# A change to a kernel

A Trainium2 kernel in Tile. Each change is traced through the code before it is run; then its result is given, and at the end why.

## The inputs

From the reference program:

~~~python
kernel_name = 'mk_hybrid_d1_jaxref_r8_9efacc'
def setup_inputs(seed: int=0):
    np.random.seed(seed)
    _w = jnp.asarray
    def _L0_attn_a_setup():
        import jax, jax.numpy as jnp
        import numpy as np
        DIM = 128
        NUM_HEADS = 16
        NUM_GROUPS = 8
        def grouped_linear(x, w, b):
            B, N, Cin = x.shape
            G = w.shape[0]
            xg = x.reshape(B, N, G, Cin // G)
            out = jnp.einsum('bngi,gio->bngo', xg, w)
            out = out.reshape(B, N, -1)
            if b is not None:
                out = out + b
            return out
        key = jax.random.key(seed)
        k1, k2, k3, k4 = jax.random.split(key, 4)
        G = NUM_GROUPS
        x = jax.random.normal(k1, (2, 256, DIM), dtype=jnp.float32)
        w_qkv = jax.random.normal(k2, (G, DIM // G, 3 * DIM // G), dtype=jnp.float32) * (DIM // G) ** (-0.5)
        w_proj = jax.random.normal(k3, (G, DIM // G, DIM // G), dtype=jnp.float32) * (DIM // G) ** (-0.5)
        b_proj = jax.random.normal(k4, (DIM,), dtype=jnp.float32) * 0.02
        return {'x': x, 'w_qkv': w_qkv, 'w_proj': w_proj, 'b_proj': b_proj}
    _L0_attn_a_in = _L0_attn_a_setup()
    def _L0_attn_b_setup():
        import jax, jax.numpy as jnp
        import numpy as np
        NUM_HEADS = 16
        EPS = float(jnp.finfo(jnp.float32).eps)
        def rms_norm(x, w):
            ms = jnp.mean(x * x, axis=-1, keepdims=True)
            return x * jax.lax.rsqrt(ms + EPS) * w
        key = jax.random.key(seed)
        k = jax.random.split(key, 5)
        B, N, D = (4, 256, 128)
        Dh = D // NUM_HEADS
        return {'x': jax.random.normal(k[0], (B, N, D), dtype=jnp.float32), 'Wq': jax.random.normal(k[1], (D, D), dtype=jnp.float32) * 0.02, 'Wk': jax.random.normal(k[2], (D, D), dtype=jnp.float32) * 0.02, 'Wv': jax.random.normal(k[3], (D, D), dtype=jnp.float32) * 0.02, 'Wo': jax.random.normal(k[4], (D, D), dtype=jnp.float32) * 0.02, 'qn_w': jnp.ones((Dh,), dtype=jnp.float32), 'kn_w': jnp.ones((Dh,), dtype=jnp.float32)}
    _L0_attn_b_in = _L0_attn_b_setup()
    def _L0_ffn_setup():
        import jax, jax.numpy as jnp
        import numpy as np
        E = 16
        K = 4
        B, S, H, I = (4, 128, 128, 256)
        key = jax.random.key(seed)
        k0, k1, k2, k3 = jax.random.split(key, 4)
        scale = 0.02
        return {'hidden_states': jax.random.normal(k0, (B, S, H), jnp.float32), 'router_w': jax.random.normal(k1, (H, E), jnp.float32) * scale, 'router_b': jnp.zeros((E,), jnp.float32), 'w1': jax.random.normal(k2, (E, H, I), jnp.float32) * scale, 'b1': jnp.zeros((E, I), jnp.float32), 'w2': jax.random.normal(k3, (E, I, H), jnp.float32) * scale, 'b2': jnp.zeros((E, H), jnp.float32)}
    _L0_ffn_in = _L0_ffn_setup()
    _d = {'L0_attn_a_x': _L0_attn_a_in['x'], 'L0_attn_a_w_qkv': _L0_attn_a_in['w_qkv'], 'L0_attn_a_w_proj': _L0_attn_a_in['w_proj'], 'L0_attn_a_b_proj': _L0_attn_a_in['b_proj'], 'L0_attn_b_Wq': _L0_attn_b_in['Wq'], 'L0_attn_b_Wk': _L0_attn_b_in['Wk'], 'L0_attn_b_Wv': _L0_attn_b_in['Wv'], 'L0_attn_b_Wo': _L0_attn_b_in['Wo'], 'L0_attn_b_qn_w': _L0_attn_b_in['qn_w'], 'L0_attn_b_kn_w': _L0_attn_b_in['kn_w'], 'L0_ffn_router_w': _L0_ffn_in['router_w'], 'L0_ffn_router_b': _L0_ffn_in['router_b'], 'L0_ffn_w1': _L0_ffn_in['w1'], 'L0_ffn_b1': _L0_ffn_in['b1'], 'L0_ffn_w2': _L0_ffn_in['w2'], 'L0_ffn_b2': _L0_ffn_in['b2']}
    _x0 = _d['L0_attn_a_x']
    _d['L0_attn_a_x'] = jax.random.normal(jax.random.fold_in(jax.random.key(seed), 1), (8, 256, 128), dtype=_x0.dtype)
    del _x0
    return _d
~~~

## The kernel

This version passes the check below. Parts that the changes do not touch are left out, as marked.

~~~python
from contextlib import ExitStack
import concourse.bass as bass
import concourse.tile as tile
from concourse import mybir
from concourse.masks import make_identity, make_upper_triangular
from concourse._compat import with_exitstack
F32 = mybir.dt.float32
BF16 = mybir.dt.bfloat16
I32 = mybir.dt.int32
AF = mybir.ActivationFunctionType
ALU = mybir.AluOpType
AX = mybir.AxisListType
P = 128
LN_EPS = 1e-5
RMS_EPS = 1.1920928955078125e-07
TOPK = 4
DEN_MIN = 1e-15
DEN_MAX = 1e15
CAP = 320
# ... lines 20 to 41 left out
):
    nc = tc.nc
    B, N, C = x_in.shape
    G, CG, _ = w_qkv.shape
    E, _, I = w1.shape
    D = qn_w.shape[0]
    H = C // D
    NT = B * N // P
    TB = N // P
    NI = I // P
    SH = B // 2
    S = D + 1
    W = 32
    R = 9 * D
    NH = 2
    TPH = NT // NH
    HP = P // 2
    ZR = 4
    RJ = CAP // HP
# ... lines 61 to 66 stand in the diff
    LOW = -3.0e38
    SCALE = D ** (-0.5)
    assert C == P and TB == 2 and I == 2 * P
    const = ctx.enter_context(tc.tile_pool(name="const", bufs=1))
    work = ctx.enter_context(tc.tile_pool(name="work", bufs=2))
    dram = ctx.enter_context(tc.tile_pool(name="dram", bufs=2, space=bass.MemoryType.DRAM))
    psum = ctx.enter_context(tc.tile_pool(name="psum", bufs=2, space=bass.MemoryType.PSUM))
    def ps_big(name):
        return psum.tile([P, 2, 512], F32, tag="big", name=name)
    def ps_acc(name):
# ... lines 77 to 91 stand in the diff
    xf = x_in.rearrange("b n c -> (b n) c").rearrange("(t p) c -> p t c", p=P)
    of = out.rearrange("b n c -> (b n) c").rearrange("(t p) c -> p t c", p=P)
    x_sb = const.tile([P, NT, C], F32, name="x_sb")
    def load_x(b0, b1_):
        ts = slice(b0 * TB, b1_ * TB)
        nc.sync.dma_start(x_sb[:, ts, :], xf[:, ts, :])
    OG = 3 * C // G
# ... lines 99 to 115 left out
    ident = const.tile([P, P], F32, name="ident")
    make_identity(nc, ident)
# ... lines 118 to 120 left out
    def block_weights():
        w = work.tile([P, G, OG], F32, tag="xs", name="wqkv_a", bufs=3)
        for dst, o0, o1 in ((w, 0, OG), (wo_a.rearrange("p (g o) -> p g o", g=G), OG, OG + CG)):
            n = o1 - o0
            nc.vector.tensor_tensor(
                dst,
                wg[:, o0:o1].unsqueeze(1).to_broadcast([P, G, n]),
                blocks.unsqueeze(2).to_broadcast([P, G, n]),
                ALU.mult,
# ... lines 130 to 136 left out
    for i in range(NV):
        v = const.tile([P, TB, VW], F32, name=f"vst{i}")
        nc.gpsimd.memset(v, 0.0)
        ones = v[:, :, 0 : H * W].rearrange("p t (h w) -> p t h w", w=W)
        nc.gpsimd.memset(ones[:, :, :, S + D : S + D + 1], 1.0)
        vst.append(v)
    bp_bc = const.tile([P, C], F32, name="bp_bc")
# ... lines 144 to 150 stand in the diff
    loaded = [[] for _ in range(NH)]
    def after(ins, others):
        for o in others:
            tc.add_manual_dep(
                ins.ins,
                o.ins.name,
                mybir.DependencyInfo(mybir.DependencyClass.Sync, mybir.DependencyReason.DATA),
                reason="rows by index",
            )
# ... lines 160 to 164 left out
    nc.gpsimd.iota(first_i, pattern=[[-CAP, E]], base=TOP, channel_multiplier=0)
    first = const.tile([P, E], F32, name="first")
    nc.gpsimd.tensor_copy(first, first_i)
    spare_i = const.tile([P, TPH, TOPK], I32, name="spare_i")
    nc.gpsimd.iota(
        spare_i,
        pattern=[[-P * TOPK, TPH], [-1, TOPK]],
        base=TOP - E * CAP,
        channel_multiplier=-TOPK,
    )
    limit = const.tile([P, TOPK], F32, name="limit")
    for c, rows in enumerate(LIMITS):
        nc.gpsimd.memset(limit[:, c : c + 1], float(TOP - rows + 1))
    spare = const.tile([P, TPH, TOPK], F32, name="spare")
# ... lines 179 to 188 left out
    raw = []
    pace = []
    def paced(ins):
        after(ins, pace[-1:])
        return ins
    def clear_rows(i, j, n):
# ... lines 195 to 201 stand in the diff
        raw.append(w)
        nc.sync.dma_start(w[: E * NI, 4, :], b1.rearrange("e (n i) -> (e n) i", i=P))
        for i, wi in enumerate((Wq, Wk, Wv, Wo)):
            nc.sync.dma_start(w[:, i, :], wi)
    def load_router():
        nc.sync.dma_start(rw_sb, router_w)
        nc.sync.dma_start(rb_bc, router_b.partition_broadcast(P))
    def load_b2():
        b2p = b2.rearrange("(r a) c -> a r c", a=2)
        for a in range(2):
            nc.sync.dma_start(
                b2_bc[a * HP : (a + 1) * HP], b2p[a : a + 1].to_broadcast((HP, NPAIR, C))
            )
    def load_norms(d0, d1):
        for d in range(d0, d1):
            for i, w in enumerate((qn_w, kn_w)):
                nc.sync.dma_start(
                    wn[d * H : (d + 1) * H, i : i + 1],
                    w[d : d + 1].unsqueeze(1).to_broadcast((H, 1)),
                )
    def load_experts(r):
        paced(nc.sync.dma_start(w1_sb[r], w1[2 * r : 2 * r + 2].rearrange("e h i -> h e i")))
# ... lines 224 to 226 left out
    def transpose_weights():
        w = raw.pop()
        pt = ps_tr("pt_b1")
        nc.tensor.transpose(pt[:, : E * NI], w[: E * NI, 4, :], ident[: E * NI, : E * NI])
        nc.vector.tensor_copy(b1T, pt[:, : E * NI])
        pt = ps_tr("pt_w")
        for i in range(4):
            nc.tensor.transpose(pt[:, i * C : (i + 1) * C], w[:, i, :], ident)
# ... lines 235 to 238 left out
        nc.vector.tensor_copy(wqkv_b[:, 2 * C :], pt[:, 2 * C : 3 * C])
        nc.vector.tensor_copy(wo_b, pt[:, 3 * C :])
    def centre_weights():
        pm = ps_tr("pt_m")
        nc.tensor.matmul(pm[:, : 3 * C], means, wqkv_b, start=True, stop=True)
        nc.vector.tensor_tensor(wqkv_b, wqkv_b, pm[:, : 3 * C], ALU.subtract)
# ... lines 245 to 251 stand in the diff
    for lg in logits:
        nc.gpsimd.memset(lg, LOW)
    mv = [const.tile([P, NT, 2], F32, name=f"mv{i}") for i in range(2)]
    rstd = [const.tile([P, NT, 1], F32, name=f"rstd{i}") for i in range(2)]
    def ln_stats(k, t):
        st = work.tile([P, 6], F32, tag="st", name="st", bufs=4)
        nc.vector.bn_stats(st, x_sb[:, t, :])
        nc.vector.bn_aggr(mv[k % 2][:, t, :], st)
    def newton(y, v, t):
        nc.vector.tensor_tensor(t, v, y, ALU.mult)
        nc.vector.scalar_tensor_tensor(t, t, -0.5, y, ALU.mult, ALU.mult)
        nc.vector.scalar_tensor_tensor(y, t, 1.5, y, ALU.add, ALU.mult)
    def rsqrt(dst, v, name):
        t = work.tile(list(v.shape), F32, tag="rs_t" + name, name="rs_t", bufs=1)
        ti, di = t.bitcast(I32), dst.bitcast(I32)
        nc.vector.tensor_scalar(ti, v.bitcast(I32), 1, None, ALU.logical_shift_right)
        nc.vector.tensor_scalar(di, ti, -1, 0x5F3759DF, ALU.mult, ALU.add)
        for _ in range(3):
            newton(dst, v, t)
    def exp_rsqrt(dst, v, name):
        t = work.tile(list(v.shape), F32, tag="rs_t" + name, name="rs_t", bufs=1)
# ... lines 273 to 275 left out
    def ln_rstd(k, t0, t1, how):
        n = t1 - t0
        r = rstd[k % 2][:, t0:t1]
        v = work.tile([P, n, 1], F32, tag=f"rs_v{n}", name="rs_v", bufs=1)
        nc.vector.tensor_scalar(v, mv[k % 2][:, t0:t1, 1:2], LN_EPS, None, ALU.add)
        how(r, v, f"l{n}")
    def logs_and_exps():
        nc.scalar.preload_act_table_set("natural_log_exp_and_others")
    class Group:
# ... lines 285 to 296 stand in the diff
                ALU.subtract,
                ALU.mult,
            )
# ... lines 300 to 306 stand in the diff
        g.hT = hT
    def split2(g, w):
        s, pq = g.parts, g.pq
        r = work.tile([P, 2, N], F32, tag="rest", name="rest")
        if w is None:
            nc.vector.tensor_tensor(r, pq, s[:, :, 0, :], ALU.subtract)
        else:
            for i in range(2):
                nc.vector.scalar_tensor_tensor(
                    r[:, i, :], pq[:, i, :], w[:, i : i + 1], s[:, i, 0, :], ALU.mult, ALU.subtract
# ... lines 317 to 325 left out
    def stack_out(g):
        s = g.parts
        qd = dram.tile([3, P, N], BF16, tag="qd", name="qd", bufs=3)
        kd = dram.tile([5, P, N], BF16, tag="kd", name="kd", bufs=3)
# ... lines 330 to 333 left out
    def stack_in(g, parts=1):
        qd, kd = g.qkd
        g.qst = work.tile([P, H, N], BF16, tag="qst", name="qst")
        g.kst = work.tile([P, H, N], BF16, tag="kst", name="kst")
        n = H // parts
        two = nc.sync if parts == 1 else nc.scalar
        for h in range(0, H, n):
            for i in range(3):
                for q, to, of in ((two, g.qst, qd), (nc.sync, g.kst, kd[i : i + 3])):
                    q.dma_start(
                        to[i * 3 * D : (i + 1) * 3 * D, h : h + n],
                        of.rearrange("a (d h) n -> (a d) h n", d=D)[:, h : h + n],
                    )
    def cells(g):
        v = vst[g.t0 // TB % NV]
# ... lines 349 to 375 left out
    def add_bias(g):
        xs = x_sb[:, g.t0 : g.t1, :]
        nc.gpsimd.tensor_tensor(
            xs, xs, bp_bc.unsqueeze(1).to_broadcast([P, g.n, C]), ALU.add
# ... lines 380 to 384 left out
    def project_b1(g):
        g.sq = []
        g.qkv = work.tile([P, TB, 3 * C], F32, tag="qkv", name="qkv", bufs=3)
        for i in range(TB):
# ... lines 389 to 396 left out
            g.sq.append(sq)
    def squares_b(g):
        g.ss = work.tile([P, TB, 2, H], F32, tag="ss", name="ss")
        for i, sq in enumerate(g.sq):
            nc.vector.tensor_reduce(
                g.ss[:, i], sq.rearrange("p (n d h) -> p n h d", n=2, d=D), AX.X, ALU.add
            )
    def project_b2(k, g, how):
# ... lines 405 to 407 left out
        nc.vector.tensor_scalar(own, mv[k % 2][:, g.t0 : g.t1, 1:2], LN_EPS, None, ALU.add)
        eps = work.tile([P, g.n, 1], F32, tag=f"ne{g.n}", name="ne")
        nc.vector.tensor_scalar(eps, own, RMS_EPS, None, ALU.mult)
        nc.vector.scalar_tensor_tensor(
# ... lines 412 to 414 left out
            eps.to_broadcast([P, g.n, 2 * H]),
            ALU.mult,
            ALU.add,
        )
        how(n.r, n.v, f"n{g.n}")
    def project_b3(g):
        g.v, to = cells(g)
        for i in range(TB):
# ... lines 423 to 425 left out
            nc.vector.tensor_tensor(a, a, r.unsqueeze(2).to_broadcast([P, 2, D, H]), ALU.mult)
            nc.vector.tensor_scalar(
# ... lines 428 to 431 left out
                ALU.mult,
            )
    def project_b4(g):
        pq = ps_tr("pt_qk")[:, : 2 * N].rearrange("p (i n) -> p i n", i=2)
        s = work.tile([P, 2, 3, N], BF16, tag="split", name="qk_parts", bufs=3)
        for i in range(2):
            for t in range(TB):
                nc.tensor.transpose(
                    pq[:, i, t * P : (t + 1) * P], g.qkv[:, t, i * C : (i + 1) * C], ident
# ... lines 441 to 445 left out
    def at(n, f, *args):
        hooks.setdefault(n, []).append(lambda: f(*args))
    def late(n, f, *args):
        lates.setdefault(n, []).append(lambda: f(*args))
# ... lines 450 to 452 left out
    def attention(which, w_out, groups, k_next, base):
        batches = [(b, hf, jj) for b in range(B) for hf in range(2) for jj in range(2)]
        exs, accs = {}, {}
        def scores(n):
            b, hf, jj = batches[n]
            kst, qst = groups[b].kst, groups[b].qst
            exs[n] = []
            for u in range(2):
                ps = ps_big("ps_st")
                for hh in range(2):
                    h = (hf * 4 + 2 * u + hh) * 2 + jj
                    for c in range(TB):
                        nc.tensor.matmul(
                            ps[:, hh, c * N : (c + 1) * N],
                            kst[0:R, h, c * P : (c + 1) * P],
# ... lines 468 to 471 left out
                ex = work.tile([P, 2, TB, N], F32, tag="ex", name="ex", bufs=4)
                pace.append(
                    nc.scalar.activation(
                        ex, ps.rearrange("p h (c n) -> p h c n", c=TB), AF.Exp, scale=SCALE
                    )
                )
                exs[n].append(ex)
        def weigh(n):
# ... lines 480 to 483 left out
            ex = exs.pop(n)
            for c in range(TB):
                for i in range(4):
                    h = (hf * 4 + i) * 2 + jj
                    v0 = h * W + (0 if jj else S)
                    nc.tensor.matmul(
                        acc[32 * i : 32 * i + 32, hf * N : (hf + 1) * N],
                        groups[b].v[:, c, v0 : v0 + W],
                        ex[i // 2][:, i % 2, c, :],
# ... lines 493 to 495 left out
            if n % SEQ == SEQ - 1:
                av = work.tile([P, 2, N], F32, tag="av", name="av", bufs=1)
                nc.scalar.copy(av, accs.pop(b).rearrange("p (f n) -> p f n", f=2))
                accs[b, "av"] = av
        def finish2(b):
            av = accs.pop((b, "av"))
            pt = ps_tr("pt_o")
            for c in range(TB):
                for f in range(2):
                    nc.tensor.transpose(
                        pt[:, (c * 2 + f) * P : (c * 2 + f + 1) * P],
                        av[:, f, c * P : (c + 1) * P],
                        ident,
                    )
            accs[b, "pt"] = pt
        def weighed(b):
            pt = accs.pop((b, "pt"))
# ... lines 513 to 517 left out
            nc.vector.reciprocal(rd, a[:, :, :, D])
            o = work.tile([P, TB * C], F32, tag="o", name="o")
            nc.vector.tensor_tensor(
                o.rearrange("p (k j d) -> p k j d", j=2, d=D),
                a[:, :, :, 0:D],
                rd.unsqueeze(3).to_broadcast([P, TB * H // 2, 2, D]),
                ALU.mult,
            )
            accs[b, "o"] = o
        def finish3(b):
            o = accs.pop((b, "o"))
            pp = ps_tr("pp")
            for c in range(TB):
                nc.tensor.transpose(
                    pp[:, c * P : (c + 1) * P], o[:, c * C : (c + 1) * C], ident
# ... lines 533 to 536 left out
        def finish4(b):
            oT = accs.pop((b, "oT"))
# ... lines 539 to 548 left out
        def added(b):
            pp = accs.pop((b, "pp"))
            xs = x_sb[:, b * TB : (b + 1) * TB, :]
            nc.vector.tensor_tensor(
                xs, pp[:, : TB * C].rearrange("p (t c) -> p t c", c=C), xs, ALU.add
            )
            for c in range(TB):
                ln_stats(k_next, b * TB + c)
        for b in range(B):
            n = base + (b + 1) * SEQ + (0 if last_of_half(b) else 1)
            at(n, finish2, b)
            late(n, weighed, b)
            at(n + 1, finish3, b)
            at(n + 2, finish4, b)
            late(n + 2, added, b)
        return [(lambda n=n: scores(n), lambda n=n: weigh(n)) for n in range(len(batches))]
    def route1(g):
        ps = ps_tr("ps_lg")
        for i in range(g.n):
            nc.tensor.matmul(
                ps[:, i * E : (i + 1) * E],
# ... lines 570 to 574 left out
        g.lg = ps
    def chosen(g):
        ps = g.lg
# ... lines 578 to 580 left out
        nc.vector.tensor_tensor(
            lo,
            ps[:, : g.n * E].rearrange("p (t e) -> p t e", e=E),
            rb_bc.unsqueeze(1).to_broadcast([P, g.n, E]),
            ALU.add,
# ... lines 586 to 589 left out
        ex = work.tile([P, g.n, E], F32, tag=f"exl{g.n}", name="exl")
        nc.vector.tensor_tensor(ex, lo, top[:, :, 0:1].to_broadcast([P, g.n, E]), ALU.subtract)
        nc.vector.memset(top[:, :, TOPK:8], LOW)
        rest = work.tile([P, g.n, E + TOPK], F32, tag=f"rst{g.n}", name="rst")
        for i in range(g.n):
            nc.vector.match_replace(rest[:, i, :], top[:, i, :], lg[:, i, :], -LOW)
        mb = work.tile([P, g.n, E], BF16, tag=f"mb{g.n}", name="mb", bufs=4)
        nc.vector.tensor_scalar(mb, rest[:, :, 0:E], -LOW, None, ALU.is_equal)
        g.ex, g.mb = ex, mb
    def route2(g, earlier, exps):
        if exps:
            nc.scalar.activation(g.ex, g.ex, AF.Exp)
        else:
            nc.scalar.activation(g.ex, g.ex, AF.Tanh, scale=0.5)
            t = work.tile([P, g.n, E], F32, tag=f"exl1{g.n}", name="ex1", bufs=1)
            nc.vector.tensor_scalar(t, g.ex, -1.0, 1.0, ALU.mult, ALU.add)
            nc.vector.reciprocal(t, t)
            nc.vector.scalar_tensor_tensor(g.ex, g.ex, 1.0, t, ALU.add, ALU.mult)
        ps = ps_tr("ps_row")
        rows = ps[:, : g.n * E]
        nc.tensor.matmul(
            rows, tri, g.mb.rearrange("p t e -> p (t e)"), start=True, stop=False
        )
        before = [(o.mb[:, i], 0) for o in earlier for i in range(o.n)]
        before += [(g.mb[:, i], i + 1) for i in range(g.n - 1)]
        for n, (m, i) in enumerate(before):
            nc.tensor.matmul(
                rows[:, i * E :].rearrange("p (t e) -> p t e", e=E),
                all1,
                m.unsqueeze(1).to_broadcast([P, g.n - i, E]),
# ... lines 620 to 622 left out
        g.rows = rows
    def rows_of(f, g):
        hf = g.t0 // TPH
        r3 = g.rows.rearrange("p (t e) -> p t e", e=E)
        here = work.tile([P, g.n, E], F32, tag=f"here{g.n}", name="here")
        nc.vector.scalar_tensor_tensor(here, r3, float(CAP), g.mb, ALU.is_lt, ALU.mult)
        key = work.tile([P, g.n, E], F32, tag=f"key{g.n}", name="key")
        nc.vector.tensor_tensor(
            key, first.unsqueeze(1).to_broadcast([P, g.n, E]), r3, ALU.subtract
        )
        nc.vector.tensor_tensor(key, key, here, ALU.mult)
        top = work.tile([P, g.n, 8], F32, tag=f"top{g.n}", name="topr")
        for i in range(g.n):
            nc.vector.max(top[:, i, :], key[:, i, :])
        tk = top[:, :, 0:TOPK]
        t = g.t0 % TPH
        to = work.tile([P, g.n, TOPK], F32, tag=f"to{g.n}", name="to")
        nc.vector.tensor_tensor(to, tk, spare[:, t : t + g.n], ALU.max)
        nc.vector.tensor_scalar(
            dst[:, g.t0 : g.t1], to, -1.0, float(TOP), ALU.mult, ALU.add
        )
        if g.t1 % TPH == 0:
            nc.vector.tensor_tensor(here, r3, g.mb, ALU.add)
            nc.vector.tensor_reduce(
                most[:, f * NH + hf : f * NH + hf + 1],
                here.rearrange("p t e -> p (t e)"),
# ... lines 649 to 655 stand in the diff
        for i in range(g.n):
            for c in range(TOPK):
                ins = nc.gpsimd.indirect_dma_start(
                    out=sent[hf],
                    out_offset=bass.IndirectOffsetOnAxis(
                        ap=dst[:, g.t0 + i, c : c + 1], axis=0
                    ),
                    in_=g.h[:, i, :],
                    in_offset=None,
                )
                key = f"sent{f}{hf}"
                if scattered[hf]:
                    tc.declare_no_dep(ins.ins, group=key, reason="different rows")
# ... lines 669 to 700 stand in the diff
            after(ins, scattered[hf])
            loaded[hf].append(ins)
            if r == NPAIR - 1:
                scattered[hf].clear()
            xs[r] = x
        def turn(r, part):
            if part == 0:
                hs[r] = work.tile([P, 2, RJ, HP], F32, tag="hs", name="hs")
            x = xs[r]
# ... lines 710 to 722 stand in the diff
                turn(r + 1, a)
            ps = ps_big("ps_h")
            g = work.tile([P, NI, RJ, HP], F32, tag="ex", name="g", bufs=4)
            for n in range(NI):
                nc.tensor.matmul(
                    ps[:, n, :CAP],
                    w1_sb[r][:, a, n * P : (n + 1) * P],
                    hs[r][:, a].rearrange("p j q -> p (j q)"),
# ... lines 731 to 733 left out
            for n in range(NI):
                nc.scalar.activation(
                    g[:, n].rearrange("p j q -> p (j q)"),
                    ps[:, n, :CAP],
# ... lines 738 to 740 left out
            gs[e] = g
        def second(r, j0, j1):
            if j0 == 0:
                ys[r] = work.tile([P, RJ, C], F32, tag="ys", name="ys")
            acc = ps_acc("ps_y")
            for j in range(j0, j1):
                for n in range(NI):
                    for a in range(2):
                        nc.tensor.matmul(
                            acc[a * HP : (a + 1) * HP, (j - j0) * C : (j - j0 + 1) * C],
                            gs[2 * r + a][:, n, j, :],
                            w2_sb[r][:, a, n, :],
                            start=(n == 0),
                            stop=(n == NI - 1),
                        )
            nc.vector.tensor_tensor(
                ys[r][:, j0:j1, :],
                acc[:, : (j1 - j0) * C].rearrange("p (j c) -> p j c", c=C),
# ... lines 759 to 764 stand in the diff
                    made[hf][r * 2 * CAP : (r + 1) * 2 * CAP].rearrange("(p j) c -> p j c", j=RJ),
                    ys.pop(r),
                )
        def back(e):
            r, a = divmod(e, 2)
            if a:
                second(r, 0, JA)
                if r == NPAIR - 1:
                    second(r, JA, RJ)
            elif r:
                second(r - 1, JA, RJ)
        for r in range(NPAIR):
            at(base + (-4, -4, -3)[r] if r < 3 else base + 2 * r - 6, load, r)
# ... lines 778 to 811 stand in the diff
    def in_attention(n):
        return n % (A + NH * E) < A - 1
    def rsqrt_at(n):
        return exp_rsqrt if in_attention(n) else rsqrt
    def seq(b):
        return Group(b * TB, (b + 1) * TB)
    ga = [seq(b) for b in range(B)]
    gb = [seq(b) for b in range(B)]
    def routed(f):
        k = 2 * f + 1
        for hf in range(NH):
            earlier = []
            parts = ((0, 2), (2, 3), (3, 4)) if hf == 0 else ((0, 1), (1, 2), (2, 3), (3, 4))
            for b0, b1_ in parts:
                b0, b1_ = b0 + hf * SH, b1_ + hf * SH
                g = Group(b0 * TB, b1_ * TB)
                n = base[2 * f] + b1_ * SEQ + (3 if last_of_half(b1_ - 1) else 4)
                at(n, ln_rstd, k, g.t0, g.t1, rsqrt_at(n))
                at(n, ln_normalise, k, g, "r")
                n += 1 + (g.n > TB)
                at(n, ln_transpose, g)
                at(n + 1, route1, g)
# ... lines 834 to 839 stand in the diff
    def fetched(f, k_next):
        k = 2 * f + 1
        for hf in range(NH):
# ... lines 843 to 864 stand in the diff
                at(m + 3, project_b3, g)
                at(m + 4, project_b4, g)
                at(m + 5, split2, g, wn)
                at(m + 6, split3, g)
    def check():
        rd = rden.rearrange("p a t h -> p (a t h)")
        far = work.tile([P, 3], F32, tag="far", name="far", bufs=1)
        nc.vector.tensor_reduce(far[:, 0:1], rd, AX.X, ALU.max)
        nc.vector.tensor_reduce(far[:, 1:2], rd, AX.X, ALU.min)
        nc.vector.tensor_reduce(far[:, 2:3], most, AX.X, ALU.max)
# ... lines 875 to 877 left out
        nc.vector.tensor_scalar(bad[:, 2:3], far[:, 2:3], float(CAP), None, ALU.is_gt)
# ... lines 879 to 883 left out
        nc.vector.tensor_reduce(n_bad, pb[0:1, 0:3], AX.X, ALU.add)
        nc.vector.tensor_copy(flag, n_bad)
    def stats(t0, t1):
        for t in range(t0, t1):
            ln_stats(0, t)
    def start():
# ... lines 890 to 893 left out
        stats(one.t0, one.t1)
        ln_rstd(0, one.t0, one.t1, exp_rsqrt)
        ln_normalise(0, one, "p")
        ln_transpose(one)
        stats(two.t0, two.t1)
        add_bias(one)
        ln_rstd(0, two.t0, two.t1, exp_rsqrt)
# ... lines 901 to 913 left out
        stats(2 * TB, NT)
        ln_rstd(0, 2 * TB, NT, exp_rsqrt)
        ln_normalise(0, three, "p")
        add_bias(three)
    NZ = E * CAP // (P * ZR)
    for j in range(NZ):
        at(3 + j, clear_rows, 0, j, NZ)
        at(13 + j + j // 3, clear_rows, 1, j, NZ)
    at(2, load_router)
    at(14, load_weights)
    at(20, load_b2)
    at(18, transpose_weights)
    at(19, centre_weights)
    for r in range(NPAIR):
        at(24 + 5 * r // 2, load_experts, r)
    for d in range(D):
        at(A + 4 + d, load_norms, d, d + 1)
    for b in range(2, B):
        n = b * SEQ - 10
        if b > 2:
            at(n, ln_normalise, 0, ga[b], "p")
            at(n, add_bias, ga[b])
        n = max(n, -1)
        at(n + 1, ln_transpose, ga[b])
        at(n + 2, project_a1, ga[b])
        late(n + 2, values_a, ga[b])
        at(n + 3, split2, ga[b], None)
        at(n + 4, split3, ga[b])
# ... lines 942 to 946 left out
    for hf in range(NH):
        units += experts(0, hf, base[1] + hf * E)
    units += attention(1, wo_b, gb, 3, base[2])
    for hf in range(NH):
        units += experts(1, hf, base[3] + hf * E)
    at(base[3] + E, check)
# ... lines 953 to 991 left out
):
    nc = tc.nc
    B, N, C = x_in.shape
    G, CG, _ = w_qkv.shape
    E, _, I = w1.shape
    D = qn_w.shape[0]
    H = C // D
    TOPK = 4
    NT = B * N // P
    TB = N // P
    CH = 4
    NCH = NT // CH
    TCH = CH * P
    NI = I // P
    NG = H // 4
    S = D + 1
    CELL = 32
# ... lines 1009 to 1011 left out
    const = ctx.enter_context(tc.tile_pool(name="const", bufs=1))
    work = ctx.enter_context(tc.tile_pool(name="work", bufs=2))
    psum = ctx.enter_context(tc.tile_pool(name="psum", bufs=2, space=bass.MemoryType.PSUM))
    def ps_big(name):
        return psum.tile([P, 2, 512], F32, tag="big", name=name)
    def ps_acc(name):
        return psum.tile([P, 512], F32, tag="acc", name=name)
    def ps_tr(name):
        return psum.tile([P, 512], F32, tag="tr", name=name)
    xf = x_in.rearrange("b n c -> (b n) c").rearrange("(t p) c -> p t c", p=P)
    of = out.rearrange("b n c -> (b n) c").rearrange("(t p) c -> p t c", p=P)
    x_sb = const.tile([P, NT, C], F32, name="x_sb")
    for j in range(NCH):
        eng = nc.sync if j % 2 == 0 else nc.scalar
        eng.dma_start(x_sb[:, j * CH : (j + 1) * CH, :], xf[:, j * CH : (j + 1) * CH, :])
    ident = const.tile([P, P], F32, name="ident")
    make_identity(nc, ident)
# ... lines 1029 to 1036 left out
    qkv = const.tile([P, NT, WID], F32, name="qkv")
# ... lines 1038 to 1058 left out
    for q in range(4):
        es = slice(q * EQ, (q + 1) * EQ)
# ... lines 1061 to 1063 left out
    for i, w in enumerate((Wq, Wk, Wv, Wo)):
# ... lines 1065 to 1069 left out
    for i in range(4):
        nc.sync.dma_start(wn_q[32 * i : 32 * i + D, :], qn_w.unsqueeze(1))
        nc.scalar.dma_start(wn_k[32 * i : 32 * i + D, :], kn_w.unsqueeze(1))
# ... lines 1073 to 1075 left out
    def transpose_weights():
        pt = ps_tr("pt_b1")
        nc.tensor.transpose(pt[:, : E * NI], b1_n, ident[: E * NI, : E * NI])
        nc.vector.tensor_copy(b1T, pt[:, : E * NI])
        pt = ps_tr("pt_w")
        for i in range(4):
            nc.tensor.transpose(pt[:, i * C : (i + 1) * C], wb_n[:, i, :], ident)
        nc.vector.tensor_copy(wqkv_b, pt[:, : 3 * C])
        nc.vector.tensor_copy(wo_b, pt[:, 3 * C :])
    probs = const.tile([P, NT, E + TOPK], F32, name="probs")
    nc.vector.memset(probs, -1.0)
    mv = [const.tile([P, NT, 2], F32, name=f"mv{i}") for i in range(2)]
    n_ln = [0]
    def ln_stats(t):
        st = work.tile([P, 6], F32, tag="st", name="st", bufs=4)
        nc.vector.bn_stats(st, x_sb[:, t, :])
        nc.vector.bn_aggr(mv[n_ln[0] % 2][:, t, :], st)
    def ln_transposed(after_chunk):
        m = mv[n_ln[0] % 2]
        n_ln[0] += 1
        rstd = work.tile([P, NT, 1], F32, tag="rstd", name="rstd")
        hT = work.tile([P, NCH, TCH], F32, tag="hT", name="hT")
        for j in range(NCH):
            ts = slice(j * CH, (j + 1) * CH)
            nc.scalar.activation(rstd[:, ts], m[:, ts, 1:2], AF.Sqrt, bias=eps_ln)
            nc.vector.reciprocal(rstd[:, ts], rstd[:, ts])
        for j in range(NCH):
            pt = ps_tr("pt_h")
            for i in range(CH):
                t = j * CH + i
                h = work.tile([P, C], F32, tag="h", name="h", bufs=4)
                nc.vector.tensor_scalar(
                    h, x_sb[:, t, :], m[:, t, 0:1], rstd[:, t, :], ALU.subtract, ALU.mult
                )
                nc.tensor.transpose(pt[:, i * P : (i + 1) * P], h, ident)
# ... lines 1111 to 1117 left out
    def group(t, slot, g):
        c0 = 4 * g * CELL + slot * S
        return qkv[:, t, c0 : c0 + 4 * CELL]
    def attention(w_in, w_out, normed, bias):
        if normed:
            ss = work.tile([P, NT, 2, H], F32, tag="ss", name="ss", bufs=1)
        def project(j, hT):
            for i in range(CH):
# ... lines 1126 to 1130 left out
                src = pq[:, : 3 * C].rearrange("p (n h d) -> p n h d", n=3, d=D)
                nc.vector.tensor_copy(slots(t, 3), src)
                if normed:
                    sq = work.tile([P, 2, H, D], F32, tag="sq", name="sq")
                    nc.scalar.activation(sq, slots(t, 2), AF.Square)
                    nc.vector.tensor_reduce(ss[:, t], sq, AX.X, ALU.add)
            if normed:
                ts = slice(j * CH, (j + 1) * CH)
                nc.scalar.activation(ss[:, ts], ss[:, ts], AF.Sqrt, bias=eps_rms, scale=1.0 / D)
                nc.vector.reciprocal(ss[:, ts], ss[:, ts])
# ... lines 1141 to 1145 left out
            if bias is not None:
                xs = x_sb[:, j * CH : (j + 1) * CH, :]
# ... lines 1148 to 1182 left out
        def largest(b, u):
            qT, kT, _, _ = seqs[b]
            g, i0 = divmod(2 * u, 4)
            ps = ps_big("ps_s")
# ... lines 1187 to 1218 left out
        def weigh(b, u):
            _, kT, q2T, got = seqs[b]
            g, i0 = divmod(2 * u, 4)
            ps = ps_big("ps_st")
# ... lines 1223 to 1232 left out
            ex = work.tile([P, 2, TB, N], F32, tag="ex", name="ex", bufs=3)
# ... lines 1234 to 1293 left out
    def ffn(last):
# ... lines 1295 to 1319 left out
        sm = work.tile([P, NT, 1], F32, tag="sm", name="sm", bufs=1)
# ... lines 1321 to 1338 left out
        def begin(j):
# ... lines 1340 to 1344 left out
            rows = work.tile([P, E // 4, TCH], F32, tag="rows", name="rows")
# ... lines 1346 to 1350 left out
        def hidden(j, e):
            rows, _ = chunks[j]
# ... lines 1353 to 1355 left out
            ps = ps_big("ps_h")
# ... lines 1357 to 1372 left out
        def combine(j, e, g):
            acc = chunks[j][1]
            for n in range(NI):
                nc.tensor.matmul(
                    acc,
                    w2_sb[:, e, n, :],
                    g[:, n, :],
                    start=False,
                    stop=(e == E - 1 and n == NI - 1),
                )
        def end(j):
# ... lines 1384 to 1391 left out
            xs = x_sb[:, j * CH : (j + 1) * CH, :]
# ... lines 1393 to 1417 left out
def kernel_body(tc: tile.TileContext, *args):
    nc = tc.nc
    with tc.tile_pool(name="flag", bufs=1) as pool:
# ... lines 1421 to 1444 left out
def kernel(**inputs):
# ... lines 1446 to 1452 left out
    for name in _INS:
        a = _np.ascontiguousarray(inputs[name])
        arrays[f"in_{name}_dram"] = a
        args.append(nc.dram_tensor(f"in_{name}_dram", a.shape, _mybir.dt.from_np(a.dtype), kind="ExternalInput").ap())
    for i, (shape, dtype) in enumerate(_OUTS):
        dt = _mybir.dt.from_np(_np.dtype(dtype))
        args.append(nc.dram_tensor(f"out_{i}_dram", shape, dt, kind="ExternalOutput").ap())
# ... lines 1460 to 1464 left out
~~~

## The check

Each version is built for the chip and then run in the instruction-level simulator with its race detector on. The run must end, and the outputs must be finite and agree with the reference within bounds. A version can fail by a data race, a semaphore race, a deadlock, NaN or inf, wrong values, a read of memory that it has not written, or a refusal by the build. The simulator fills memory that was never written with NaN and refuses most reads of bytes that still belong to an earlier tile. Tile gives a tile its slot at its first write; tiles of one tag take their slots in the order in which the code first writes them, while other ready work may be reordered; a deadlock over slots is found when the kernel is built.

## Change 1, to the kernel above

~~~diff
--- before.py
+++ after.py
@@ -61,6 +61,7 @@
     NPAIR = E // 2
     SPARE = TPH * P * TOPK
     ROWS = E * CAP + SPARE
+    RW = C + E
     TOP = 1 << 14
     EARLY = TOPK // 2
     LIMITS = [(E - 2) * CAP] * EARLY + [E * CAP] * (TOPK - EARLY)
@@ -77,15 +78,15 @@
         return psum.tile([P, 512], F32, tag="acc", name=name, bufs=1)
     def ps_tr(name):
         return psum.tile([P, 512], F32, tag="tr", name=name, bufs=3)
-    zero = const.tile([P, ZR, C], F32, name="zero")
+    zero = const.tile([P, ZR, RW], F32, name="zero")
     nc.gpsimd.memset(zero, 0.0)
     def warm(n):
         ps = ps_big("ps_warm")
         for _ in range(n):
             nc.tensor.matmul(
                 ps[:, 0, :],
-                zero[:, 0, :],
-                zero.rearrange("p r c -> p (r c)"),
+                zero[:, 0, :P],
+                zero.rearrange("p r c -> p (r c)")[:, :512],
                 start=True,
                 stop=True,
             )
@@ -144,7 +145,7 @@
     nc.gpsimd.dma_start(bp_bc, b_proj.partition_broadcast(P))
     rw_sb = const.tile([P, E], F32, name="rw_sb")
     rb_bc = const.tile([P, E], F32, name="rb_bc")
-    sent = [dram.tile([ROWS, C], F32, name=f"sent{i}", bufs=1) for i in range(NH)]
+    sent = [dram.tile([ROWS, RW], F32, name=f"sent{i}", bufs=1) for i in range(NH)]
     made = [dram.tile([E * CAP, C], F32, name=f"made{i}", bufs=1) for i in range(NH)]
     cleared = [[] for _ in range(NH)]
     scattered = [[] for _ in range(NH)]
@@ -195,7 +196,7 @@
         rows = sent[i][0 : E * CAP].rearrange("(q p m r) c -> q p m (r c)", p=P, q=n, r=ZR)
         z = zero.rearrange("p r c -> p (r c)").unsqueeze(1)
         cleared[i].append(
-            paced(nc.sync.dma_start(rows[j], z.to_broadcast([P, rows.shape[2], ZR * C])))
+            paced(nc.sync.dma_start(rows[j], z.to_broadcast([P, rows.shape[2], ZR * RW])))
         )
     def load_weights():
         w = work.tile([P, 5, C], F32, tag="xs", name="w_raw", bufs=3)
@@ -245,7 +246,6 @@
     rden = const.tile([P, 2, NT, H], F32, name="rden")
     dst = const.tile([P, NT, TOPK], I32, name="dst")
     src = const.tile([P, NT, TOPK], I32, name="src")
-    wgt = const.tile([P, NT, TOPK], F32, name="wgt")
     most = const.tile([P, 2 * NH], F32, name="most")
     logits = [const.tile([P, 4, E + TOPK], F32, name=f"logits{i}") for i in range(2)]
     n_lg = [0]
@@ -285,12 +285,12 @@
         def __init__(self, t0, t1):
             self.t0, self.t1, self.n = t0, t1, t1 - t0
     def ln_normalise(k, g, tag):
-        h = work.tile([P, g.n, C], F32, tag=f"h{tag}{g.n}", name="h")
+        h = work.tile([P, g.n, RW if tag == "r" else C], F32, tag=f"h{tag}{g.n}", name="h")
         g.h = h
         for i in range(g.n):
             t = g.t0 + i
             nc.vector.tensor_scalar(
-                h[:, i, :],
+                h[:, i, :C],
                 x_sb[:, t, :],
                 mv[k % 2][:, t, 0:1],
                 rstd[k % 2][:, t, :],
@@ -300,7 +300,7 @@
     def ln_transpose(g, rows=None):
         pt = ps_tr("pt_h")
         for i in range(g.n):
-            row = g.h[:, i, :] if rows is None else rows[:, g.t0 + i, :]
+            row = g.h[:, i, :C] if rows is None else rows[:, g.t0 + i, :]
             nc.tensor.transpose(pt[:, i * P : (i + 1) * P], row, ident)
         hT = work.tile([P, g.n * P], F32, tag=f"hT{g.n}", name="hT")
         nc.scalar.copy(hT, pt[:, : g.n * P])
@@ -649,7 +649,7 @@
                 AX.X,
                 ALU.max,
             )
-        g.key, g.tk = key, tk
+        g.tk = tk
     def send(f, g):
         hf = g.t0 // TPH
         before_all = list(loaded[hf] or cleared[hf])
@@ -669,32 +669,25 @@
                 tc.add_to_no_dep_group(key, ins.ins)
                 after(ins, before_all)
                 scattered[hf].append(ins)
+    def weights(g):
+        w = g.h[:, :, C:]
+        nc.vector.tensor_tensor(w, g.ex, g.mb, ALU.mult)
+        sm = work.tile([P, g.n, 1], F32, tag=f"sm{g.n}", name="sm")
+        nc.vector.tensor_reduce(sm, w, AX.X, ALU.add)
+        nc.vector.reciprocal(sm, sm)
+        nc.vector.tensor_tensor(w, w, sm.to_broadcast([P, g.n, E]), ALU.mult)
     def route3(g):
-        ts = slice(g.t0, g.t1)
         nc.vector.tensor_tensor(
             g.tk, g.tk, limit.unsqueeze(1).to_broadcast([P, g.n, TOPK]), ALU.max
         )
-        shape = [P, g.n, TOPK, E]
-        pick = work.tile(shape, F32, tag=f"pick{g.n}", name="pick", bufs=1)
-        nc.vector.tensor_tensor(
-            pick,
-            g.key.unsqueeze(2).to_broadcast(shape),
-            g.tk.unsqueeze(3).to_broadcast(shape),
-            ALU.is_equal,
+        nc.vector.tensor_scalar(
+            src[:, g.t0 : g.t1], g.tk, -1.0, float(TOP), ALU.mult, ALU.add
         )
-        nc.vector.tensor_tensor(pick, pick, g.ex.unsqueeze(2).to_broadcast(shape), ALU.mult)
-        w = wgt[:, ts]
-        nc.vector.tensor_reduce(w, pick, AX.X, ALU.add)
-        sm = work.tile([P, g.n, 1], F32, tag=f"sm{g.n}", name="sm")
-        nc.vector.tensor_reduce(sm, w, AX.X, ALU.add)
-        nc.vector.reciprocal(sm, sm)
-        nc.vector.tensor_tensor(w, w, sm.to_broadcast([P, g.n, TOPK]), ALU.mult)
-        nc.vector.tensor_scalar(src[:, ts], g.tk, -1.0, float(TOP), ALU.mult, ALU.add)
     def experts(f, hf, base):
-        xs, hs, gs, ys = {}, {}, {}, {}
+        xs, hs, gs, ys, ws = {}, {}, {}, {}, {}
         JA = 3
         def load(r):
-            x = work.tile([P, RJ, C], F32, tag="xs", name="xs", bufs=3)
+            x = work.tile([P, RJ, RW], F32, tag="xs", name="xs", bufs=3)
             ins = nc.sync.dma_start(
                 x, sent[hf][r * 2 * CAP : (r + 1) * 2 * CAP].rearrange("(p j) c -> p j c", j=RJ)
             )
@@ -710,13 +703,19 @@
             j0, j1 = ((0, JA), (JA, RJ))[part]
             pt = ps_tr("pt_x")
             for j in range(j0, j1):
-                nc.tensor.transpose(pt[:, (j - j0) * P : (j - j0 + 1) * P], x[:, j, :], ident)
+                nc.tensor.transpose(pt[:, (j - j0) * P : (j - j0 + 1) * P], x[:, j, :C], ident)
             nc.scalar.copy(
                 hs[r][:, :, j0:j1, :],
                 pt[:, : (j1 - j0) * P].rearrange("p (j a q) -> p a j q", a=2, q=HP),
             )
             if part == 1:
                 del xs[r]
+                w = work.tile([P, RJ, 1], F32, tag="ws", name="ws", bufs=3)
+                for a in range(2):
+                    ps = slice(a * HP, (a + 1) * HP)
+                    e = C + 2 * r + a
+                    nc.vector.tensor_copy(w[ps], x[ps, :, e : e + 1])
+                ws[r] = w
         def front(e):
             r, a = divmod(e, 2)
             if r + 1 < NPAIR:
@@ -759,6 +758,12 @@
                 b2_bc[:, r, :].unsqueeze(1).to_broadcast([P, j1 - j0, C]),
                 ALU.add,
             )
+            nc.vector.tensor_tensor(
+                ys[r][:, j0:j1, :],
+                ys[r][:, j0:j1, :],
+                ws[r][:, j0:j1].to_broadcast([P, j1 - j0, C]),
+                ALU.mult,
+            )
             if j1 == RJ:
                 del gs[2 * r], gs[2 * r + 1]
                 nc.scalar.dma_start(
@@ -778,34 +783,22 @@
         at(base - 2, turn, 0, 0)
         at(base - 2, turn, 0, 1)
         return [(lambda e=e: front(e), lambda e=e: back(e)) for e in range(E)]
-    yg = {}
-    many = []
-    def fetch(t, c0, c1, last=False):
-        if last:
-            i = t % 4
-            if i == 0:
-                many.append(work.tile([P, 4, TOPK, C], F32, tag="kst", name="yg4"))
-            yg[t] = many[-1][:, i]
-        elif c0 == 0:
-            yg[t] = work.tile([P, TOPK, C], F32, tag="yg", name="yg", bufs=4)
+    added_last = {}
+    def fetch(ts, c0, c1):
         for c in range(c0, c1):
-            nc.gpsimd.indirect_dma_start(
-                out=yg[t][:, c, :],
-                out_offset=None,
-                in_=made[t // TPH][0 : LIMITS[c]],
-                in_offset=bass.IndirectOffsetOnAxis(ap=src[:, t, c : c + 1], axis=0),
-            )
-    def combine(t, k_next):
-        y = yg.pop(t)
-        x = x_sb[:, t, :]
-        for c in range(TOPK):
-            nc.vector.scalar_tensor_tensor(
-                x, y[:, c, :], wgt[:, t, c : c + 1], x, ALU.mult, ALU.add
-            )
-        if k_next is not None:
-            ln_stats(k_next, t)
-        else:
-            nc.sync.dma_start(of[:, t, :], x)
+            for t in ts:
+                ins = nc.gpsimd.indirect_dma_start(
+                    out=x_sb[:, t, :],
+                    out_offset=None,
+                    in_=made[t // TPH][0 : LIMITS[c]],
+                    in_offset=bass.IndirectOffsetOnAxis(ap=src[:, t, c : c + 1], axis=0),
+                    compute_op=ALU.add,
+                )
+                if c:
+                    after(ins, [added_last[t]])
+                added_last[t] = ins
+    def store(t):
+        nc.sync.dma_start(of[:, t, :], x_sb[:, t, :])
     A = SEQ * B
     base = [0, A, A + NH * E, 2 * A + NH * E]
     END = base[3] + NH * E
@@ -834,6 +827,7 @@
                 late(n + 1, chosen, g)
                 at(n + 2, route2, g, list(earlier), in_attention(n + 2))
                 late(n + 2, rows_of, f, g)
+                late(n + 2, weights, g)
                 late(n + 2, send, f, g)
                 late(n + 3, route3, g)
                 earlier.append(g)
@@ -843,22 +837,25 @@
             end = base[k] + (hf + 1) * E
             ts = [hf * TPH + i for i in range(TPH)]
             last = k_next is None and hf == NH - 1
-            n = TPH if last else 4
-            for t in ts[:n]:
-                at(end - 1, fetch, t, 0, EARLY, last)
-            for t in ts[:n]:
-                at(end + 1, fetch, t, EARLY, TOPK)
-            for i, t in enumerate(ts):
-                m = end + ((4, 5, 6, 7, 8, 10, 12, 14) if last else (5, 5, 6, 7, 9, 11, 13, 15))[i]
-                if i >= n:
-                    at(m - 3, fetch, t, 0, TOPK)
-                at(m, combine, t, k_next)
+            early = ts if last else ts[:4]
+            at(end - 1, fetch, early, 0, EARLY)
+            if last:
+                at(end + 1, fetch, ts, EARLY, TOPK)
+            else:
+                for i, n in ((0, 1), (2, 1)):
+                    at(end + n, fetch, ts[i : i + 2], EARLY, TOPK)
+                for i, n in ((4, 4), (6, 7)):
+                    at(end + n, fetch, ts[i : i + 2], 0, TOPK)
             if k_next is None:
+                for i, t in enumerate(ts):
+                    at(end + 4 + i, store, t)
                 continue
             for i, m in enumerate((6, 8, 12, 16)):
                 g = gb[hf * SH + i]
                 m += end
                 at(m, ln_transpose, g, x_sb)
+                for t in (g.t0, g.t0 + 1):
+                    at(m + 1, ln_stats, k_next, t)
                 at(m + 1, project_b1, g)
                 at(m + 2, squares_b, g)
                 at(m + 2, project_b2, k_next, g, rsqrt_at(m + 2))
~~~

### Trace

1. Hunks in order.
 - `RW = C + E` = 144.
 - `zero` becomes [P,4,144]; `warm` slices it.
 - `sent` rows widen to 144; `clear_rows` broadcasts 576 floats.
 - `wgt` goes.
 - `ln_normalise` makes an RW-wide `h` for tag "r" and writes `:C`; `ln_transpose` reads `:C`.
 - `g.key` goes.
 - A new `weights(g)` fills `g.h[:, :, C:]`; `route3` keeps only `limit` and `src`.
 - Tag `xs` widens. A new tag `ws` (3 slots) is filled in `turn`. `second` multiplies `ys` by it.
 - `fetch` becomes an accumulating gather into `x_sb`; `combine` and the `yg` tiles go; `store` is new.
 - `weights` is hooked before `send`. The schedule of fetches, `ln_stats` and stores changes.

2. Sizes: B=8 and N=256 give NT=16, TB=2, TPH=8, NPAIR=8, RJ=320/64=5. In `clear_rows`, E*CAP=5120 and NZ=10, so 5120=(10)(128)(m)(4) and m=1. The destination is [128,1,576] and z is [128,1,576]. The shapes agree. `warm` has a stationary [128,128] and a moving [128,512] from 576 columns, into `ps[:, 0, :]` of 512 fp32, which is one bank. All columns of `zero` are memset.

3. Are all 144 columns of `g.h` written before the scatter? `ln_normalise` writes 0..127 for each i. `weights` writes 128..143 with `nc.vector.tensor_tensor(w, g.ex, g.mb, ALU.mult)`, shapes [P,n,16] each. The hooks at n+2 are `route2` (final `g.ex`), then lates `rows_of`, `weights`, `send`. `chosen` made `g.mb` at n+1. So the writer is traced before `in_=g.h[:, i, :]`, and Tile orders the DMA behind it. Both sides of the scatter are 144 wide.

4. Are the weights the same numbers? Previously four picks of `ex` were normalised by their sum. Now `ex*mb` over 16 columns holds the same four values, with `mb` equal to 1 where `match_replace` replaced. The sum is the same up to order. In the tanh branch, (1+t)/(1-t) is finite for a non-positive argument, because t ≤ 0 makes the divisor at least 1; unchosen entries are then times 0. The largest entry gives 1, so `sm` ≥ 1 and the reciprocal is finite.

5. Does the weight reach the right row? Expert e's token has row e*CAP+rank, from key = TOP - e*CAP - rank. `load(r)` places row r*640+p*5+j at [p,j]. Partitions 0..63 hold 320 rows, expert 2r; 64..127 hold expert 2r+1. `e = C + 2 * r + a` picks column 128+2r+a. For r=0 it is 128 and 129, for r=3 it is 134 and 135, for r=7 it is 142 and 143, the last in range. `acc[a * HP : (a + 1) * HP, ...]` from `gs[...][:, n, j, :]` has partition a*64+q and block j, the same [p,j]. `ys` gets `b2` before the multiply, so the weight scales the bias too, as the old combine did.

6. Rows without a token in f=0 are zero, including weights, so `ys`=0. In f=1 such rows keep old finite tokens and weights. Would anyone gather them? `src` names only rows that f=1 scattered, except a dropped choice, whose count `most` exposes to `check`. No stale value reaches x on the printed path.

7. `ws` slots: `turn(r+1,1)` runs in `front(2r+1)`; ws[r+1] takes the slot of ws[r-2], last read by `second(r-2, JA, RJ)` in `back(2r-2)`. The `ex` tag with 4 slots already needs g(2r-2) freed by `back(2r)` before g(2r+2) is written, so the back unit trails by at most about one, and the three slots of `ws` are looser. ws[0] of the next half comes at base-2, when the ws slots it needs is that of pair 5, read by back(12); base-2 is the previous half's e=14. No cycle shows. The copy reads `x` before the `xs` slot is released, since it is an accessor of that tile. Its operands start at partitions 0 or 64 on both sides and are SBUF fp32, legal for VectorE. The new in-place multiply follows the `b2` add on the same engine; Tile supplies the wait.

8. The accumulating gather: it is issued from GpSimd, which the Trainium skill's DMA page names as the only place for accumulation. The same page warns that another access to the same bytes in between is lost. For one t, c=1,2,3 each get `after(ins, [added_last[t]])`, a Sync edge on the previous gather. In f=1 c=0 has no manual edge, but follows `added`'s vector write to the same bytes, tracked as a write after a write. Readers of x_sb in `ln_normalise` for "r" come earlier and are tracked likewise. Destination partitions and tiles t are disjoint, so no element is named twice.

9. Is `made` written, in trace order, before each gather? c=0,1 read `[0 : 4480]`, pairs 0..6, at end-1; the remaining choices over 5120 rows are at end+1 or later, and the old code had those same earliest points. New points end+4 and end+7 are later still. Choice c=0 of four sorted experts is at most 12, c=1 at most 13, both below row 4480.

10. Consumers, k_next=2: tiles 0-3 are complete at end+1, `ln_transpose(g, x_sb)` at end+6 and end+8; tiles 4,5 fetched at end+4, read at end+12; tiles 6,7 at end+7, read at end+16. `ln_stats` at m+1 is appended before `project_b2` at m+2, which reads `mv[0]`. Are any stats missing? Both tiles of each of the eight groups get one.

11. Stores: in the non-last half tile i is stored at end+4+i; tiles 4..7 at end+8..11, after fetches at end+4 and end+7. In the last half all fetches precede end+4. The last hook is END+11, below the old END+14, so the tail loop reaches it. The store is a DMA reading `x_sb` behind the last gather, and the chain of edges covers the earlier three.

12. Space: `xs` grows 320 bytes times 3; `h` grows 64 bytes a tile; `zero` 256. `yg` frees 4 x 2048 bytes, `pick` and `wgt` more. The total falls. The `kst` tag loses a user of equal size (8192 bytes).

13. `wgt`, `g.key`, `yg` and `combine` have no printed reader left. The riskiest access is the repeated accumulate on `x_sb[:, t, :]`; `after(ins, [added_last[t]])` closes it. Whether the builder takes `compute_op` on a gather is not printed, but the engine rule permits it. The forecast is a pass.

Verdict before the run: it passes the check (chance of passing: 85 in 100).

### Result

The version passed the check. It also gave the right result on a Trainium2 chip.

## Why change 1 passed

A near version deadlocked:

~~~text
DeadlockException: Deadlock detected!
Tile xs_2218 (needed by I-2219, InstDMACopy from kernel.py::691) is waiting for a slot of tag 'xs' (without tag= or offset=, a tile's tag is its name) of pool 'work' (bufs=3); all of that tag's slots are held by xs_1801, xs_1988, xs_2066.
Tile ws_2037 (needed by I-2038, InstTensorCopy from kernel.py::717) is waiting for a slot of tag 'ws' (without tag= or offset=, a tile's tag is its name) of pool 'work' (bufs=2); all of that tag's slots are held by ws_1846, ws_1957.
Tile ps_y_2100 (needed by I-2101, InstMatmult from kernel.py::748) is waiting for a slot of tag 'acc' of pool 'psum' (bufs=1); all of that tag's slots are held by ps_y_2046.
[cut]
~~~

From that version to this one:

~~~diff
--- before.py
+++ after.py
@@ -711,5 +711,5 @@
             if part == 1:
                 del xs[r]
-                w = work.tile([P, RJ, 1], F32, tag="ws", name="ws")
+                w = work.tile([P, RJ, 1], F32, tag="ws", name="ws", bufs=3)
                 for a in range(2):
                     ps = slice(a * HP, (a + 1) * HP)
~~~

The easiest place to break was the new `ws` tile. `turn(r+1, 1)` in `front(2r+1)` writes `ws[r+1]`, while `ws[r-1]` is last read by `second(r-1, JA, RJ)` in `back(2r)`. Where `front(2r+1)` is traced ahead of `back(2r)`, three weight tiles are alive: r-1, r and r+1. `work.tile([P, RJ, 1], F32, tag="ws", name="ws", bufs=3)` gives each a slot; `ws[r+1]` then reuses that of `ws[r-2]`, last read in `back(2r-2)`.

The near version lacked `bufs=3`, so the pool's `bufs=2` applied. Its message has `ws_2037` waiting while `ws_1846` and `ws_1957` hold both slots. Likely, `ps_y_2046`, whose number follows soon after, is the accumulator of `second(r-1, JA, RJ)`. The multiply that would release `ws_1846` then stands behind the copy that waits for its slot, on the same engine, and so does the bias add that would free `ps_y_2046`. `ps_y_2100` and `xs_2218` waiting fits that blockage. The message does not name the closing pair.

The deciding rule comes from the message and the code: where an engine issues its instructions in the order written, and the reads that would free a slot stand behind the next tile's first write on that engine, a tag needs a slot for each tile still to be read when the next is first written, and one more for that next tile.

The accumulating gathers are the other risk. `after(ins, [added_last[t]])` orders each after the last, as the Trainium skill's DMA page requires.

The trace in hindsight. The forecast was right. Step 7 decided it: three `ws` slots make `ws[r+1]` reuse that of `ws[r-2]`, read in `back(2r-2)`. Its estimate of how far the back unit trails rested on the left-out loop over the units, and its bound from the `ex` tag supports it: g(2r-2) must be released by `back(2r)` before g(2r+2) is written. The step called `ws` looser but did not test two slots, which fail. Step 13 left open whether the builder takes `compute_op` on a gather; the pass and the right result on the chip settle that for this version. Step 8's ordering is also consistent with the chip result.

To carry over. When a software-pipelined loop gains a tile written in the front stage and read in the back stage, both on an engine that issues its instructions in the order written, count the tiles still unread in traced order when the next is first written, add one for the next, and compare with the tag's `bufs`, the pool default included.
